# A change to a kernel

A Trainium2 kernel in raw Bass. Each change is traced through the code before it is run; then its result is given, and at the end why.

## The inputs

From the reference program:

~~~python
kernel_name = 'mk_seq_preln_d1_jaxref_r8_926a77'
_drawn_inputs = setup_inputs
def setup_inputs(seed: int=0):
    np.random.seed(seed)
    _w = jnp.asarray
    def _L0_attn_setup():
        import jax, jax.numpy as jnp
        import numpy as np
        HIDDEN = 256
        HEADS = 32
        HEAD_DIM = HIDDEN // HEADS
        MAX_POS = 64
        TABLE = 2 * MAX_POS - 1
        def _rel_bias(rel_pos, seq_len):
            pos = jnp.arange(seq_len)
            rel = pos[None, :] - pos[:, None] + (MAX_POS - 1)
            rel = jnp.clip(rel, 0, TABLE - 1)
            return rel_pos[rel].mean(axis=-1)
        key = jax.random.key(seed)
        k = jax.random.split(key, 6)
        B, S = (16, 64)
        return {'hidden_states': jax.random.normal(k[0], (B, S, HIDDEN), dtype=jnp.float32), 'wq': jax.random.normal(k[1], (HIDDEN, HIDDEN), dtype=jnp.float32) * 0.02, 'wk': jax.random.normal(k[2], (HIDDEN, HIDDEN), dtype=jnp.float32) * 0.02, 'wv': jax.random.normal(k[3], (HIDDEN, HIDDEN), dtype=jnp.float32) * 0.02, 'wo': jax.random.normal(k[4], (HIDDEN, HIDDEN), dtype=jnp.float32) * 0.02, 'rel_pos': jax.random.normal(k[5], (TABLE, HEAD_DIM), dtype=jnp.float32)}
    _L0_attn_in = _L0_attn_setup()
    def _L0_ffn_setup():
        import jax, jax.numpy as jnp
        import numpy as np
        GROUP_SIZE = 64
        def ternary_quant(w_fp32, g=GROUP_SIZE):
            w = w_fp32.astype(jnp.bfloat16)
            w_g = w.reshape(-1, g)
            scale = jnp.clip(jnp.mean(jnp.abs(w_g), axis=-1, keepdims=True), 1e-08, None)
            q = jnp.clip(jnp.round(w_g / scale), -1, 1)
            w_hat = (q * scale).reshape(w.shape)
            return w + jax.lax.stop_gradient(w_hat - w)
        def rms_norm(x):
            eps = jnp.finfo(x.dtype).eps.astype(jnp.float32)
            xf = x.astype(jnp.float32)
            inv = jax.lax.rsqrt(jnp.mean(xf * xf, axis=-1, keepdims=True) + eps)
            return (xf * inv).astype(x.dtype)
        key = jax.random.key(seed)
        k1, k2, k3 = jax.random.split(key, 3)
        B, S, D = (2, 256, 256)
        H = 4 * D
        x = jax.random.normal(k1, (B, S, D), dtype=jnp.float32).astype(jnp.bfloat16)
        w_gate_up = jax.random.normal(k2, (2 * H, D), dtype=jnp.float32) * 0.02
        w_proj = jax.random.normal(k3, (D, H), dtype=jnp.float32) * 0.02
        return {'x': x, 'w_gate_up': w_gate_up, 'w_proj': w_proj}
    _L0_ffn_in = _L0_ffn_setup()
    _d = {'L0_attn_hidden_states': _L0_attn_in['hidden_states'], 'L0_attn_wq': _L0_attn_in['wq'], 'L0_attn_wk': _L0_attn_in['wk'], 'L0_attn_wv': _L0_attn_in['wv'], 'L0_attn_wo': _L0_attn_in['wo'], 'L0_attn_rel_pos': _L0_attn_in['rel_pos'], 'L0_ffn_w_gate_up': _L0_ffn_in['w_gate_up'], 'L0_ffn_w_proj': _L0_ffn_in['w_proj']}
    _x0 = _d['L0_attn_hidden_states']
    _d['L0_attn_hidden_states'] = jax.random.normal(jax.random.fold_in(jax.random.key(seed), 1), (8, 512, 256), dtype=_x0.dtype)
    del _x0
    return _d
def setup_inputs(seed=0):
    import zlib
    import numpy as np
    out = dict(_drawn_inputs(seed))
    spreads = {}
    factors = {'L0_attn_wq': 8.0,
     'L0_attn_wk': 8.0,
     'L0_attn_wv': 8.0,
     'L0_attn_wo': 8.0,
     'L0_attn_rel_pos': 8.0}
    for name, (base, spread) in spreads.items():
        noise = np.random.default_rng([zlib.crc32(name.encode()), seed]).standard_normal(out[name].shape)
        drawn = base * np.exp(spread * noise) if base else spread * noise
        out[name] = jnp.asarray(drawn.astype(out[name].dtype))
    for name, factor in factors.items():
        out[name] = (out[name] * factor).astype(out[name].dtype)
    return out
~~~

## The kernel

This version passes the check below. Parts that the changes do not touch are left out, as marked.

~~~python
import concourse.bass as bass
from concourse import mybir
from contextlib import ExitStack
F32 = mybir.dt.float32
BF16 = mybir.dt.bfloat16
F16 = mybir.dt.float16
ALU = mybir.AluOpType
ACT = mybir.ActivationFunctionType
AX = mybir.AxisListType
P = 128
B, S, D = 8, 512, 256
H, HD = 32, 8
T = S // P
C = D // P
GH = 4
GB = H // GH
NG = B * GB
# ... lines 18 to 24 left out
PARTS = 3
# ... lines 26 to 31 left out
FT = 2 * FF // P
# ... lines 33 to 36 left out
NT = B * T
FIRST_BANKS = (0, 1, 4, 5)
R0 = S - MAX_POS
N_GU = FT // 4
# ... lines 41 to 48 left out
def least(q, step, u, n):
    return q * step + u >= n if isinstance(q, int) else True
def below(q, step, u, n, count):
    return q * step + u + n < count if isinstance(q, int) else True
# ... lines 53 to 68 left out
def build(nc, x, wq_t, wk_t, wv_t, wo_t, rel, rel_rev, w_gu, w_p, eye, anti, hot_c, far_hi, far_lo, key_rows, out):
    with ExitStack() as ctx:
# ... lines 71 to 77 left out
        d["ctx_scr"] = scratch("ctx_scr", [B * H, HD, S], F32)
        d["inv_scr"] = scratch("inv_scr", [B * H, S], F32)
        for name in ("wq", "wk", "wv", "wo"):
            d[name] = sb(name, [P, C, D])
# ... lines 82 to 88 left out
        d["w_hat_p"] = sb("w_hat_p", [P, C, FF], BF16)
        d["w_guT"] = sb("w_guT", [P, C, 2 * FF], BF16)
        d["w_pT"] = sb("w_pT", [P, FF // P, D], BF16)
        d["ps"] = ctx.enter_context(nc.psum_tensor("ps", [P, 8, S], F32))
# ... lines 93 to 135 left out
def build_projections(nc, d, x, wq_t, wk_t, wv_t, wo_t, rel, rel_rev, w_gu, w_p, eye, anti, hot_c,
                      far_hi, far_lo, key_rows):
    ps, v_all = d["ps"], d["v_all"]
    WB = 3 * D
    NQ = WB // QG
    with ExitStack() as ctx:
# ... lines 142 to 147 left out
        xnT = sb("xnT", [P, 2, C, S])
# ... lines 149 to 201 left out
        v_done = sem("v_done")
# ... lines 203 to 208 left out
        flip_done = sem("flip_done")
        flip_copied = sem("flip_copied")
# ... lines 211 to 217 left out
        def transposes(pe, q, u):
# ... lines 219 to 222 left out
            for c in range(C):
# ... lines 224 to 226 left out
        with nc.Block() as block:
            @block.sync
            def _(sp):
# ... lines 230 to 276 left out
                def body(q, u):
                    b = 2 * q + u
                    if below(q, 2, u, 2, B):
                        load(q + 1, u)
                    if isinstance(q, int) and b >= B - 2:
                        for a in range(4):
                            sp.wait_ge(parts_out[a], 16 * PARTS)
                        load_operands(sp, d, b - (B - 2), b - (B - 2))
# ... lines 285 to 291 left out
                    if below(q, 2, u, 2, B):
                        load_raw(q + 1, u)
                    if isinstance(q, int) and b == 0:
                        shifted_rows()
                    if isinstance(q, int) and b == 1:
                        static_rows()
                span(sp, B, 2, body)
            @block.gpsimd
            def _(pool):
# ... lines 301 to 323 left out
                def body(q, u):
                    reset()
                    if below(q, 2, u, 1, B):
                        roots(q + u, 1 - u)
                    ternary(q, u)
                span(pool, B, 2, body)
            @block.vector
            def _(dve):
# ... lines 332 to 376 left out
                def split_qk(q, u, a, step):
# ... lines 378 to 383 left out
                    elif step == 1:
                        landed("rest")
                        mark(nc.vector.tensor_copy(split[:, a, 1, :], rest[:, v, :]), "second part")
                    else:
                        landed("second part")
# ... lines 389 to 412 left out
                norm(0, 0)
                bias_means()
                def body(q, u):
                    if not (isinstance(q, int) and q == 0 and u == 0):
                        reset()
                    more = below(q, 2, u, 1, B)
                    if more:
                        moments(q + u, 1 - u)
                    if least(q, 2, u, 1):
                        dve.wait_ge(parts_ready, 4 * (2 * q + u))
                    if more:
                        step_of_signs = lambda step: signs(q, u, step)
                    else:
                        step_of_signs = lambda step: None
                        for step in range(5):
                            signs(q, u, step)
                    split_qk(q, u, 0, 0)
                    step_of_signs(0)
                    split_qk(q, u, 0, 1)
                    step_of_signs(1)
                    split_qk(q, u, 0, 2)
                    if more:
                        norm(q + u, 1 - u)
                    split_qk(q, u, 1, 0)
                    step_of_signs(2)
                    split_qk(q, u, 1, 1)
                    step_of_signs(3)
                    split_qk(q, u, 1, 2)
                    dve.wait_ge(parts_ready, 4 * (2 * q + u) + 1)
                    split_qk(q, u, 2, 0)
                    step_of_signs(4)
                    split_qk(q, u, 2, 1)
                    dve.wait_ge(parts_ready, 4 * (2 * q + u) + 2)
                    split_qk(q, u, 3, 0)
                    split_qk(q, u, 2, 2)
                    split_qk(q, u, 3, 1)
                    split_qk(q, u, 3, 2)
                    if isinstance(q, int) and 2 * q + u == 1:
                        far_bias()
                span(dve, B, 2, body)
                dve.wait_ge(v_copied, T * B)
                nc.vector.memset(ps[:, 6, :], 0.0)
            @block.scalar
            def _(act):
                def copy_T(q, u):
                    b = 2 * q + u
                    for c in range(C):
                        act.wait_ge(xT_done, 2 * b + c + 1)
                        nc.scalar.copy(xnT[:, u, c, :], ps[:, c, :]).then_inc(xT_copied, 1)
                def raw(q, u):
                    b = 2 * q + u
                    act.wait_ge(raw_in[u], 32 * q + 32)
                    if least(q, 2, u, 1):
                        act.wait_ge(sign_ready, b)
                    if least(q, 2, u, 2):
                        act.wait_ge(hat_ready, b - 1)
                    nc.scalar.copy(w_bf[:, u], w_raw[:, u, :]).then_inc(raw_parts, 1)
                    nc.scalar.activation(w_abs[:], w_raw[:, u, :], ACT.Abs).then_inc(raw_parts, 1)
                    nc.scalar.activation(w_sgn[:], w_raw[:, u, :], ACT.Sign).then_inc(raw_parts, 1)
                def bias_rows(step):
                    left, middle, right = slice(0, R0), slice(R0, R0 + TABLE), slice(R0 + TABLE, EXT)
                    if step == 0:
                        act.wait_ge(beta_ready, 1)
                        nc.scalar.copy(ext[:, left], beta[:, 0, 0:1].broadcast_to([1, R0]))
                        nc.scalar.copy(ext[:, middle], beta[:, 0, :])
                        nc.scalar.copy(ext[:, right], beta[:, 0, TABLE - 1:TABLE].broadcast_to([1, EXT - R0 - TABLE]))
                    elif step == 1:
                        nc.scalar.copy(ext_parts[:, :, left], beta_parts[:, :, 0:1].broadcast_to([1, PARTS, R0]))
                    elif step == 2:
                        nc.scalar.copy(ext_parts[:, :, middle], beta_parts[:])
                        nc.scalar.copy(ext_parts[:, :, right],
                                       beta_parts[:, :, TABLE - 1:TABLE].broadcast_to([1, PARTS, EXT - R0 - TABLE]))
                    else:
                        nc.scalar.copy(ends[:, 0, :], beta_parts[:, :, 0])
                        nc.scalar.copy(ends[:, 1, :], beta_parts[:, :, TABLE - 1]).then_inc(ext_ready, 1)
                def turned_table():
                    for n in range(4):
                        act.wait_ge(flip_done, n // 2 + 1)
                        nc.scalar.copy(toepf[:, HALF * n:HALF * n + HALF],
                                       ps[:, 6 + n % 2, D:D + HALF]).then_inc(flip_copied, 1)
# ... lines 493 to 499 stand in the diff
                        nc.scalar.copy(d["bias_q"][row:row + 32, qt, lo:hi], toepf[row:row + 32, base + lo:base + hi])
                copy_T(0, 0)
                raw(0, 0)
                def body(q, u):
                    b = 2 * q + u
                    for a in range(4):
                        act.wait_ge(qk_done, 4 * b + a + 1)
                        if least(q, 2, u, 1):
                            act.wait_ge(parts_out[a], 16 * PARTS * b)
                        nc.scalar.activation(split[:, a, 0, :], ps[:, 2 + a, :], ACT.Copy,
# ... lines 510 to 524 stand in the diff
                span(act, B, 2, body)
            @block.tensor
            def _(pe):
                pe.wait_ge(id_in, 16)
                transposes(pe, 0, 0)
                pe.wait_ge(wts_in, 64)
                def body(q, u):
                    b = 2 * q + u
                    pe.wait_ge(xT_copied, 2 * b + 2)
                    for a in range(4):
                        w = d[("wq", "wk")[a // 2]]
                        if least(q, 2, u, 1):
                            pe.wait_ge(parts_ready, 4 * b + a - 3)
                        for c in range(C):
                            last = nc.tensor.matmul(ps[:, 2 + a, :], w[:, c, P * (a % 2):P * (a % 2) + P],
                                                    xnT[:, u, c, :], start=(c == 0), stop=(c == C - 1))
# ... lines 541 to 546 stand in the diff
                        for c in range(C):
# ... lines 548 to 554 stand in the diff
                        for n in range(4):
                            if n == 2:
                                pe.wait_ge(flip_copied, 2)
                            last = nc.tensor.matmul(ps[:, 6 + n % 2, D:D + HALF], anti32[:],
                                                    toep[:, HALF * n:HALF * n + HALF], start=True, stop=True)
                            if n % 2:
                                last.then_inc(flip_done, 1)
                span(pe, B, 2, body)
def ahead(q, u, n):
    return q + (u + n) // NBUF, (u + n) % NBUF
def feed_forward(nc, d, x, out, ctx):
    ps, w_guT, w_pT = d["ps"], d["w_guT"], d["w_pT"]
    NF = FF // P
    def sb(name, shape, dt=F32):
        return ctx.enter_context(nc.sbuf_tensor(name, shape, dt))
    def sem(name):
        return ctx.enter_context(nc.semaphore(name))
    cT = sb("cT", [P, 4, C, P])
    inv_sums = sb("inv_sums", [P, 4, C, P])
    xr = sb("xr", [P, 4, D])
    y = sb("y", [P, 4, D])
    ys = sb("ys", [P, D])
    x_hl = sb("x_hl", [P, 2, 2, D], F16)
    x_T = sb("x_T", [P, 2, 4, P], F16)
    sil = sb("sil", [P, FF])
    hh = sb("hh", [P, 2, FF])
    squares = sb("squares", [P, FF])
    sq_sum = sb("sq_sum", [P, 2])
    h_hi = sb("h_hi", [P, 2, FF], F16)
    h_lo = sb("h_lo", [P, 2, FF], F16)
    h_T = sb("h_T", [P, 2, NF, P], F16)
    o_sb = sb("o_sb", [P, 2, D])
    stats = sb("stats2", [P, 6])
    mean_var = sb("mean_var2", [P, 2, 2])
    consts = sb("consts2", [P, 4])
    var_eps = sb("var_eps2", [P, 1])
    root = sb("root", [P, 1])
    rstd = sb("rstd2", [P, 2])
    ms_eps = sb("ms_eps", [P, 1])
    inv = sb("inv", [P, 2])
    in_done = [sem(f"tile_in{u}") for u in range(4)]
    own = sem("ffn_own")
    pool_own = sem("ffn_pool_own")
    var_ready = sem("var_ready2")
    rstd_ready = sem("rstd_ready2")
    c_ready = sem("c_ready")
    wo_done = sem("wo_done")
    y_ready = sem("y_ready")
    xs_ready = sem("xs_ready")
    xt_done = sem("xt_done")
    xt_copied = sem("xt_copied")
    gate_done = sem("gate_done")
    up_done = sem("up_done")
    silu_done = sem("silu_done")
    h_ready = sem("h_ready")
    sq_done = sem("sq_done")
    inv_ready = sem("inv_ready")
    hi_ready = sem("hi_ready")
    lo_ready = sem("lo_ready")
    ht_done = sem("ht_done")
    ht_copied = sem("ht_copied")
    down_done = sem("down_done")
    o_ready = sem("o_ready")
    o_out = [sem("o_out0"), sem("o_out1")]
    wo_ps = ps[:, 0, 0:D]
    down_ps = ps[:, 1, D:2 * D]
    x_ps = ps[:, 1, 0:D].bitcast(F16).rearrange("p (j i) -> p j i", i=P)
    h_ps = [ps[:, 6 + a, :].bitcast(F16).rearrange("p (j i) -> p j i", i=P) for a in range(2)]
    def sync(sp):
        def load(q, u):
            if least(q, 4, u, 4):
                sp.wait_ge(y_ready, 4 * q + u - 3)
            for c in range(C):
                heads = d["ctx_scr"][bass.ds(H * q + (H // C) * c, H // C)]
                sp.dma_start(cT[:, u, c, :], heads[:, :, P * u:P * u + P]).then_inc(in_done[u], 16)
                inv = d["inv_scr"][bass.ds(H * q + (H // C) * c, H // C), P * u:P * u + P]
                sp.dma_start(inv_sums[:, u, c, :], inv.unsqueeze(1).broadcast_to([H // C, HD, P])
                             ).then_inc(in_done[u], 16)
            sp.dma_start(xr[:, u, :], x[q, P * u:P * u + P, :]).then_inc(in_done[u], 16)
        def store(q, u):
# ... lines 635 to 638 left out
        def others(all_stored):
            def body(q, u):
                if below(q, 4, u, 4, NT):
                    if not isinstance(q, int):
# ... lines 643 to 678 left out
    def vector(dve):
# ... lines 680 to 734 left out
        def others(last_inverses):
            def body(q, u):
                reset()
                hidden(q, u)
                if isinstance(q, int) and 4 * q + u == 0:
# ... lines 740 to 791 left out
    def tensor(pe):
        def project(q, u):
# ... lines 794 to 797 left out
            for c in range(C):
                last = nc.tensor.matmul(wo_ps, cT[:, u, c, :], d["wo"][:, c, :],
                                        start=(c == 0), stop=(c == C - 1))
            last.then_inc(wo_done, 1)
        def transpose_x(q, u):
# ... lines 803 to 808 left out
            for a in range(2):
                for c in range(C):
# ... lines 811 to 825 left out
        def transpose_h(q, u):
            t = 4 * q + u
            for a, (part, ready) in enumerate(((h_hi, hi_ready), (h_lo, lo_ready))):
# ... lines 829 to 831 left out
                for j in range(NF):
                    last = nc.tensor.transpose(h_ps[a][:, j, :], part[:, u % 2, P * j:P * j + P], d["id_16"][:])
# ... lines 834 to 851 left out
        def others(banks_free):
            def body(q, u):
# ... lines 854 to 856 left out
                if isinstance(q, int) and 4 * q + u == 1:
# ... lines 858 to 869 left out
def attention(nc, d, ctx, next_stage):
    ps, v_all, bias_q, hot, near_t = d["ps"], d["v_all"], d["bias_q"], d["hot"], d["near_t"]
# ... lines 872 to 912 left out
    def sync(sp):
# ... lines 914 to 946 left out
        def body(q, u):
            if isinstance(q, int) and NBUF * q + u == 0:
                load_operands(sp, d, NBUF - 1, NBUF - 1)
                for a in range(4):
                    sp.wait_ge(d["parts_out"][a], 16 * PARTS * B)
# ... lines 952 to 959 left out
            if isinstance(q, int) and q > 0:
# ... lines 961 to 990 left out
    def vector(dve):
        link, reset, _, _ = make_link(dve, own)
        def split_max(q, u, step):
            g = NBUF * q + u
            n = GH * T
            part = [max_parts[:, u % 2, n * a:n * a + n] for a in range(PARTS)]
            if step == 0:
# ... lines 998 to 1003 left out
                nc.vector.tensor_scalar(part[0], row_max[:, u % 2, :], -1.0, None, ALU.mult).then_inc(own, 1)
            elif step == 1:
                dve.wait_ge(own, 1)
                nc.vector.scalar_tensor_tensor(out=max_rest[:], in0=row_max[:, u % 2, :], scalar=-1.0,
                                               in1=part[0], op0=ALU.mult, op1=ALU.subtract).then_inc(own, 1)
            elif step == 2:
                dve.wait_ge(own, 2)
                nc.vector.tensor_copy(part[1], max_rest[:]).then_inc(own, 1)
            else:
                dve.wait_ge(own, 3)
                nc.vector.tensor_tensor(part[2], max_rest[:], part[1], ALU.subtract).then_inc(maxp_ready, 1)
        def invert(q, u):
            dve.wait_ge(sums_in[u % 2], 16 * GH * (2 * q + u // 2 + 1))
            if least(q, NBUF, u, 2):
                dve.wait_ge(inv_out[u % 2], 16 * (2 * q + u // 2))
            nc.vector.reciprocal(inv_sb[:, u % 2, :], sums_sb[:, u % 2, :]).then_inc(inv_ready, 1)
        def near_bias(q, u, kt):
            lo, hi = window(kt)
            dve.wait_ge(raw_done, T * (NBUF * q + u) + kt + 1)
            near = ps[:, 2 + BY_DVE, lo:hi]
            nc.vector.tensor_tensor(near, near, bias_k[:, kt, 0:hi - lo], ALU.add).then_inc(near_added, 1)
        def maxima(q, u, first=False):
            v = u % 2
            if least(q, NBUF, u, 1):
                dve.sem_clear(s_done[1 - v])
            for i in range(GH * T):
                dve.wait_ge(s_done[v], i + 1)
                bank = FIRST_BANKS[i % 4] if first else i % 2
                last = nc.vector.tensor_tensor_reduce(out=ps[:, bank, :], in0=ps[:, bank, :],
                                                      in1=bias_q[:, i % T, :], scale=1.0, scalar=-3.0e38,
                                                      op0=ALU.add, op1=ALU.max,
                                                      accum_out=row_max[:, v, i:i + 1])
                last.then_inc(s_maxed, 1)
                if i % T == 0 and not first:
                    near_bias(*ahead(q, u, -2), i // T)
                if i in (1, 2, 3, 4) and least(q, NBUF, u, 1):
                    split_max(*ahead(q, u, -1), i - 1)
                if i == 8 and least(q, NBUF, u, 4):
                    invert(*ahead(q, u, -4))
        maxima(0, 0, first=True)
        maxima(0, 1, first=True)
        dve.wait_ge(bias_copied, 1)
        def body(q, u):
            if below(q, NBUF, u, 2, NG):
                maxima(*ahead(q, u, 2))
            else:
                if NBUF * q + u == NG - 2:
                    for step in range(4):
                        split_max(NG // NBUF - 1, NBUF - 1, step)
                if NBUF * q + u == NG - 1:
                    invert(q, 0)
                    invert(q, 1)
                    first_norms(0)
                for kt in range(T):
                    near_bias(q, u, kt)
                    if NBUF * q + u == NG - 1 and kt >= 1:
                        first_norms(kt)
        first_norms, feed_forward_others = ff_vector(dve)
        span(dve, NG, NBUF, body)
        invert(NG // NBUF - 1, 2)
        feed_forward_others(lambda: invert(NG // NBUF - 1, 3))
    def scalar(act):
        def copy_max(q, u):
            g = NBUF * q + u
            act.wait_ge(maxT_done, g + 1)
            if least(q, NBUF, u, 2):
                act.wait_ge(max_in[u % 2], 16 * PARTS * (2 * q + u // 2))
            nc.scalar.copy(max_rows[:, u % 2, :], ps[0:PARTS * GH * T, 7, 0:P]).then_inc(maxr_ready, 1)
        def copy_ctx(q, u):
            g = NBUF * q + u
            act.wait_ge(pv_done, T * (g + 1))
            if least(q, NBUF, u, 2):
                act.wait_ge(ctx_out[u % 2], 16 * GH * (2 * q + u // 2))
                act.wait_ge(sums_in[u % 2], 16 * GH * (2 * q + u // 2))
            nc.scalar.copy(ctx_sb[:, u % 2, :], ps[:, 6, :]).then_inc(ctx_ready, 1)
        act.wait_ge(ones_ready, 1)
        for kt in range(T):
            act.wait_ge(bias_done, kt // 2 + 1)
            for j in range(4):
                lo, hi, _ = strip(4 * kt + j)
                off = lo - window(kt)[0]
                last = nc.scalar.copy(bias_k[32 * j:32 * j + 32, kt, off:off + hi - lo],
                                      ps[32 * j:32 * j + 32, 2 + kt // 2,
                                         2 * P * (kt % 2) + off:2 * P * (kt % 2) + off + hi - lo])
        last.then_inc(bias_copied, 1)
        for n in range(N_GU + C):
            act.wait_ge(hat_T, n + 1)
            bank = ps[:, 2 + n % 2, :].bitcast(BF16)
            if n < N_GU:
                dst = d["w_guT"][:, :, 4 * P * n:4 * P * n + 4 * P].rearrange("p c (a i) -> p c a i", a=4)
                for c in range(C):
                    last = nc.scalar.copy(dst[:, c], bank.rearrange("p (a c i) -> p c a i", c=C, i=P)[:, c])
                last.then_inc(hat_copied, 1)
# ... lines 1097 to 1104 stand in the diff
                for pair in range(2):
                    act.wait_ge(st_done, 8 * g + 2 * kt + pair + 1)
                    if pair == 1:
                        act.wait_ge(near_added, T * g + kt + 1)
                    if pair == 0 and (least(q, NBUF, u, 1) or kt >= 2):
                        act.wait_ge(pv_done, T * g + kt - 1)
                    bank = 2 + 2 * pair
                    nc.scalar.activation(probs[:, kt % 2, 2 * pair:2 * pair + 2, :],
                                         ps[:, bank:bank + 2, :], ACT.Exp).then_inc(exp_done, 1)
                if kt == 0 and least(q, NBUF, u, 1):
                    copy_ctx(*ahead(q, u, -1))
                if kt == 1 and below(q, NBUF, u, 1, NG):
                    copy_max(*ahead(q, u, 1))
        span(act, NG, NBUF, body)
        first_copy, feed_forward_others = ff_scalar(act)
        first_copy()
        copy_ctx(NG // NBUF - 1, NBUF - 1)
        feed_forward_others()
    def tensor(pe):
        def weights_T(n, part):
            if part == 0:
                if n >= 2:
# ... lines 1127 to 1140 stand in the diff
            h, qt = i // T, i % T
            if i == 0:
                pe.wait_ge(ops_in[u], 96 * q + 96)
            n = 4 if first else 2
            if least(q, NBUF, u, 1) or i >= n:
                pe.wait_ge(s_maxed, GH * T * g + i - n + 1)
            nc.tensor.matmul(ps[:, FIRST_BANKS[i % 4] if first else i % 2, :], q_op[0:S_ROWS, u, h, P * qt:P * qt + P],
                             k_op[0:S_ROWS, u, h, :], start=True, stop=True).then_inc(s_done[u % 2], 1)
        def max_T(q, u):
            g = NBUF * q + u
            pe.wait_ge(maxp_ready, g + 1)
            if least(q, NBUF, u, 1):
                pe.wait_ge(maxr_ready, g)
            nc.tensor.matmul(ps[0:PARTS * GH * T, 7, 0:P], max_parts[:, u % 2, :], d["id_bf"][:],
                             start=True, stop=True).then_inc(maxT_done, 1)
        def shifted(q, u, kt, pair, between):
            g = NBUF * q + u
            if kt == 0 and pair == 0:
                pe.wait_ge(max_in[u % 2], 16 * PARTS * (2 * q + u // 2 + 1))
            if least(q, NBUF, u, 1) or kt >= 1:
                pe.wait_ge(exp_done, 8 * g + 2 * kt + pair - 1)
            for h in (2 * pair + 1, 2 * pair):
                last = nc.tensor.matmul(ps[:, 2 + h, :], k_op[0:ALL_ROWS, u, h, P * kt:P * kt + P],
                                        q_op[0:ALL_ROWS, u, h, :], start=True, stop=(h == BY_DVE),
                                        skip_group_check=True)
                if h == BY_DVE:
                    last.then_inc(raw_done, 1)
            if kt == T - 1 and pair == 1:
                last.then_inc(qk_used, 1)
            between()
            for h in (2 * pair, 2 * pair + 1):
                if h == BY_DVE:
                    continue
                for j in range(4):
                    lo, hi, off = strip(4 * kt + j)
                    last = nc.tensor.matmul(ps[32 * j:32 * j + 32, 2 + h, lo:hi], hot[:],
                                            near_t[:, off:off + hi - lo], start=False, stop=True,
                                            skip_group_check=True)
            last.then_inc(st_done, 1)
        def values(q, u, kt):
            g = NBUF * q + u
            pe.wait_ge(exp_done, 8 * g + 2 * kt + 2)
            if kt == 0:
                pe.wait_ge(v_ready, g + 1)
                if least(q, NBUF, u, 1):
                    pe.wait_ge(ctx_ready, g)
            for h in range(GH):
                last = nc.tensor.matmul(ps[32 * h:32 * h + VW, 6, :], v_st[:, u % 2, kt, h, :],
                                        probs[:, kt % 2, h, :], start=(kt == 0), stop=(kt == T - 1),
                                        skip_group_check=True)
            last.then_inc(pv_done, 1)
        pe.wait_ge(d["rows_in"], 32)
        for kt in range(T):
            for j in range(4):
                lo, hi, off = strip(4 * kt + j)
                col = 2 * P * (kt % 2) + lo - window(kt)[0]
                last = nc.tensor.matmul(ps[32 * j:32 * j + 32, 2 + kt // 2, col:col + hi - lo], hot[:],
                                        near_t[:, off:off + hi - lo], start=True, stop=True,
# ... lines 1199 to 1209 stand in the diff
        pe.wait_ge(s_maxed, 2 * GH * T)
        def body(q, u):
            more = below(q, NBUF, u, 2, NG)
            for kt in range(T):
                def score(i):
                    if more:
                        scores(*ahead(q, u, 2), 4 * kt + i)
                for pair in range(2):
                    shifted(q, u, kt, pair, lambda: score(pair))
                score(2)
                if kt >= 1:
                    values(q, u, kt - 1)
                elif least(q, NBUF, u, 1):
                    values(*ahead(q, u, -1), T - 1)
                score(3)
                if kt == 1 and below(q, NBUF, u, 1, NG):
                    max_T(*ahead(q, u, 1))
                if kt >= 1 and isinstance(q, int) and NBUF * q + u == NG - 1:
                    if kt == 1:
                        pe.wait_ge(s_maxed, GH * T * NG)
                    first_products(kt - 1)
        first_products, feed_forward_others = ff_tensor(pe)
        span(pe, NG, NBUF, body)
        values(NG // NBUF - 1, NBUF - 1, T - 1)
        def banks_free():
            pe.wait_ge(ctx_ready, NG)
            pe.wait_ge(maxr_ready, NG)
        feed_forward_others(banks_free)
    return sync, gpsimd, vector, scalar, tensor
def kernel(**inputs):
    import numpy as np
    import concourse.bacc as bacc
    from concourse.bass_utils import run_bass_kernel_spmd
    a = {k: np.ascontiguousarray(v) for k, v in inputs.items()}
    arrays = {}
    def regroup(w):
        return np.ascontiguousarray(w.T.reshape(D, GB, GH, HD).transpose(0, 1, 3, 2).reshape(D, D))
    rel = a["L0_attn_rel_pos"]
    blk = np.arange(KB)
    row_kb = np.tile(blk, PARTS)
    q_blk = np.arange(S) // 32
    f32 = np.float32
    arrays["x"] = a["L0_attn_hidden_states"]
    arrays["wq_t"] = regroup(a["L0_attn_wq"])
    arrays["wk_t"] = regroup(a["L0_attn_wk"])
    arrays["wv_t"] = np.ascontiguousarray(a["L0_attn_wv"].T)
    arrays["wo_t"] = np.ascontiguousarray(a["L0_attn_wo"].T)
    arrays["rel"] = rel.reshape(1, TABLE * HD)
    arrays["rel_rev"] = np.ascontiguousarray(rel[::-1]).reshape(1, TABLE * HD)
    arrays["w_gu"] = a["L0_ffn_w_gate_up"]
    arrays["w_p"] = a["L0_ffn_w_proj"]
    arrays["eye"] = np.eye(P, dtype=f32)
    arrays["anti"] = np.ascontiguousarray(np.eye(P, dtype=f32)[::-1])
    arrays["hot_c"] = np.tile(np.eye(32, dtype=f32)[::-1], (PARTS, 1))
    arrays["far_hi"] = (q_blk[None, :] <= row_kb[:, None] - 3).astype(f32)
    arrays["far_lo"] = (q_blk[None, :] >= row_kb[:, None] + 3).astype(f32)
    arrays["key_rows"] = np.concatenate([(q_blk[None, :] == row_kb[:, None]).astype(f32),
                                         np.ones((PARTS, S), f32)])
    nc = bacc.Bacc("TRN2", target_bir_lowering=False, num_devices=1)
    aps = [nc.dram_tensor(f"in_{n}", v.shape, F32, kind="ExternalInput").ap() for n, v in arrays.items()]
    out = nc.dram_tensor("out_0", (B, S, D), F32, kind="ExternalOutput").ap()
    build(nc, *aps, out)
    r = run_bass_kernel_spmd(nc, [{f"in_{n}": v for n, v in arrays.items()}], core_ids=[0])
    return r.results[0]["out_0"]
~~~

## The check

Each version is built for the chip and then run in the instruction-level simulator with its race detector on. The run must end, and the outputs must be finite and agree with the reference within bounds. A version can fail by a data race, a semaphore race, a deadlock, NaN or inf, wrong values, a read of memory that it has not written, or a refusal by the build. The simulator fills memory that was never written with NaN and refuses most reads of bytes that still belong to an earlier tile.

## Change 1, to the kernel above

~~~diff
--- before.py
+++ after.py
@@ -493,7 +493,7 @@
                 def near_bias(first):
                     act.wait_ge(flip_copied, 4)
                     act.wait_ge(bias_zero, 1)
-                    for qb in (first, first + 1):
+                    for qb in range(first, first + 4):
                         lo, hi = max(0, qb - 2) * 32, min(KB, qb + 3) * 32
                         qt, row = qb // 4, 32 * (qb % 4)
                         base = S - P - P * qt
@@ -510,15 +510,15 @@
                                              scale=(HD ** -0.5, 1.0)[a // 2]).then_inc(head_part, 1)
                         if isinstance(q, int) and b == 0:
                             bias_rows(a)
-                        if isinstance(q, int) and b >= B - 2:
-                            near_bias(8 * (b - (B - 2)) + 2 * a)
+                        if isinstance(q, int) and b == B - 1:
+                            near_bias(4 * a)
                     if below(q, 2, u, 1, B):
                         copy_T(q + u, 1 - u)
                     for t in range(T):
                         act.wait_ge(v_done, 4 * b + t + 1)
                         nc.scalar.copy(v_all[:, bass.ds(GB * b, GB), t, :],
                                        ps[:, 6 + t % 2, 0:D].rearrange("p (g c) -> p g c", g=GB)).then_inc(v_copied, 1)
-                    if isinstance(q, int) and b == 1:
+                    if isinstance(q, int) and b == B - 2:
                         turned_table()
                     if below(q, 2, u, 1, B):
                         raw(q + u, 1 - u)
@@ -541,6 +541,8 @@
                         last.then_inc(qk_done, 1)
                     if below(q, 2, u, 1, B):
                         transposes(pe, q + u, 1 - u)
+                    if isinstance(q, int) and b == B - 1:
+                        pe.wait_ge(flip_copied, 4)
                     for t in range(T):
                         if least(q, 2, u, 1) or t >= 2:
                             pe.wait_ge(v_copied, 4 * b + t - 1)
@@ -548,7 +550,7 @@
                             last = nc.tensor.matmul(ps[:, 6 + t % 2, 0:D], xnT[:, u, c, P * t:P * t + P],
                                                     d["wv"][:, c, :], start=(c == 0), stop=(c == C - 1))
                         last.then_inc(v_done, 1)
-                    if isinstance(q, int) and b == 1:
+                    if isinstance(q, int) and b == B - 2:
                         pe.wait_ge(toep_in, n_toep)
                         pe.wait_ge(rel_in, 16 * 7)
                         pe.wait_ge(v_copied, 4 * b + 4)
@@ -1097,8 +1099,7 @@
             else:
                 nc.scalar.copy(d["w_pT"][:, :, P * (n - N_GU):P * (n - N_GU) + P],
                                bank.rearrange("p (j i) -> p j i", i=P)).then_inc(hat_copied, 1)
-            if n == 4:
-                copy_max(0, 0)
+        copy_max(0, 0)
         def body(q, u):
             g = NBUF * q + u
             for kt in range(T):
@@ -1127,14 +1128,14 @@
                     pe.wait_ge(hat_copied, n - 1)
                 else:
                     pe.wait_ge(bias_copied, 1)
-            for j in (2 * part, 2 * part + 1):
+            for j in range(4 * part, 4 * part + 4):
                 if n < N_GU:
                     src = d["w_hat_gu"][:, 4 * n + j // C, P * (j % C):P * (j % C) + P]
                 else:
                     src = d["w_hat_p"][:, n - N_GU, P * j:P * j + P]
                 last = nc.tensor.transpose(ps[:, 2 + n % 2, :].bitcast(BF16)[:, P * j:P * j + P], src,
                                            d["id_bf"][:])
-            if part == 3:
+            if part == 1:
                 last.then_inc(hat_T, 1)
         def scores(q, u, i, first=False):
             g = NBUF * q + u
@@ -1199,11 +1200,13 @@
                                         skip_group_check=True)
             if kt % 2:
                 last.then_inc(bias_done, 1)
+        slots = [6 + 3 * k // 2 for k in range(2 * (N_GU + C))]
         for g in range(2):
             for i in range(GH * T):
                 scores(0, g, i, first=True)
-                if i % 5 < 4 and i < 15:
-                    weights_T(3 * g + i // 5, i % 5)
+                if GH * T * g + i in slots:
+                    k = slots.index(GH * T * g + i)
+                    weights_T(k // 2, k % 2)
                 if g == 1 and i == 9:
                     max_T(0, 0)
         pe.wait_ge(hat_copied, N_GU + C)
~~~

### Trace

1. The hunks, in the order of the diff.
 - H1: ACT `near_bias(first)` covers four query blocks instead of two (`toepf` to `bias_q`).
 - H2: ACT calls `near_bias(4 * a)` only at b == B - 1. `turned_table()` moves from b == 1 to b == B - 2 (banks 6 and 7, columns D up; `flip_done`, `flip_copied`).
 - H3: PE gains `wait_ge(flip_copied, 4)` before the value loop of b == B - 1.
 - H4: PE's flip matmuls move from b == 1 to b == B - 2.
 - H5: ACT `copy_max(0, 0)` moves from after n == 4 to after the whole copy loop (bank 7, `maxT_done`, `maxr_ready`).
 - H6: each `weights_T` part does four transposes, and the increment is on part 1 (banks 2 and 3, `hat_T`).
 - H7: `slots` places the twelve parts among the 32 first scores.

2. H1 and H2, coverage. Before: b = 6 gave first = 0, 2, 4, 6 and b = 7 gave 8, 10, 12, 14, two blocks each. Now b = 7 gives first = 0, 4, 8, 12 with four each. Both give qb 0..15 exactly once. The last is qb = 15: qt 3, row 96, lo = 13 * 32 = 416, hi = min(KB, 18) * 32, base = 512 - 128 - 384 = 0. The formulas are unchanged, so no new index arises.

3. Is `toepf` complete when `near_bias` reads it? ACT at b = 6 runs `turned_table`, whose four copies each carry `.then_inc(flip_copied, 1)`. At b = 7 `near_bias` starts with `act.wait_ge(flip_copied, 4)`, a real completion wait on the same engine. `act.wait_ge(bias_zero, 1)` also stays, so the zeroing still precedes. The increment of `bias_zero` is not printed, but the need now comes later than before. The readers of `bias_q` are in the attention vector stream, after this block.

4. Does the moved condition fire? B - 2 = 6 is q = 3, u = 0. The old code used `isinstance(q, int) and b >= B - 2` on ACT to cover all sixteen query blocks, so the last q is an integer. ACT and PE now test the same b == 6, and the producer and the consumer match.

5. H4 at b = 6. PE waits for `toep_in`, `rel_in` and `v_copied` at 4 * 6 + 4 = 28, which is every value copy of batches 0..6. ACT performs those 28 copies before it enters `turned_table`, so PE can pass.
 - n = 0 goes to bank 6 and n = 1 to bank 7, then `flip_done` = 1.
 - ACT copies n = 0 and 1, so `flip_copied` = 2.
 - PE passes `wait_ge(flip_copied, 2)`, writes n = 2 and 3, and `flip_done` = 2.
 - ACT copies both, so `flip_copied` = 4.
 There is no circle. The table DMAs are issued from `shifted_rows()` at SP's b = 0, fed by `bias_rows` at ACT's b = 0. Its body is left out, but its issue point precedes b = 6.

6. Can the value matmuls of b = 7 meet ACT's flip copies in banks 6 and 7? They use columns 0:D against D up, in the same banks and partitions. The Trainium skill's PSUM page says that such a pair collides even on disjoint columns, so an order is needed. At b = 7, t = 0 waits for `v_copied` >= 27, which was reached before the flips. That alone would not order it.
 In the old place, b = 2's values followed `transposes` of batch 3. The norm for batch 3 runs in DVE's b = 2 body after `split_qk(q, u, 0, 2)`, hence after ACT's first b = 2 head part. At b = 7 there is no next transpose. H3 inserts `pe.wait_ge(flip_copied, 4)` just before the t loop, and that covers all four reads.

7. Could H3's wait hang? It needs ACT to finish `turned_table` of b = 6, which needs only PE's flips, issued earlier on the PE queue. PE's b = 7 qk loop waits for `parts_ready` 25..28. Those come from DVE's splits of b = 6, fed by ACT head parts issued before `turned_table`. `xT_copied` 16 comes from `copy_T` at ACT's b = 6, also before it. `raw` for batch 7 now follows `turned_table` on ACT, but none of PE's flip waits depends on it. Progress is assured on the printed lines.

8. DVE's `wait_ge(v_copied, T * B)` = 32, then memset of bank 6. The copies of b = 7 follow the flip copies on ACT, and they depend on PE values issued after `flip_copied` = 4. All bank 6 users are finished.

9. With the flips gone from b = 1, what of PE at b = 2? Nothing stands in banks 6 and 7 except values. t = 0 waits for `v_copied` 7, which is batch 1's t = 2 copy of bank 6; t = 1 waits for 8, bank 7. Those waits suffice without the flips. The body of `far_bias` is left out, and no printed line ties it to them.

10. H6 and H7 arithmetic. w_gate_up has 2048 rows, so FF = 1024, FT = 16 and N_GU = 4; with C = 2 there are six weight groups, twelve parts. `6 + 3 * k // 2` gives 6, 7, 9, 10, 12, 13, 15, 16, 18, 19, 21, 22. All are distinct and below 32, so every part runs once. Parts 0 and 1 cover j = 0..3 and 4..7, the same eight blocks as before, and part 1 is the last, so `hat_T` counts 1..6.

11. Banks 2 and 3. n = 0 and 1 take the `bias_copied` branch, after ACT's bias reads. n = 2 at slot 12 needs `hat_copied` >= 1 (group 0, same bank 2). n = 3 at slot 15 needs 2, and n = 5 at slot 21 needs 4. ACT copies group n after `hat_T` n + 1, with nothing between. The `if part == 0` wait still precedes both halves. The first scores use banks 0, 1, 4, 5, disjoint from these.

12. H5: is there a circle between `copy_max` and PE? `max_T(0, 0)` is issued at score 16 + 9 = 25, after slot 22. It waits for `maxp_ready` 1 from DVE's `split_max(0, 0)`, at i = 1..4 of `maxima(0, 1)`, which need scores 17..20. The scores' `s_maxed` waits do not involve ACT. ACT reaches `copy_max` after all six groups, whose transposes precede `max_T`. PE's later `wait_ge(hat_copied, 6)` is met before ACT blocks there. `shifted` of group 0 needs `max_in[0]`, which follows `maxr_ready` 1; ACT supplies it without needing `shifted`.
 `max_T(1)` waits for `maxr_ready` >= 1, so the bank 7 read is finished before its overwrite. ACT copies maxima in the order 0, 1, 2, and the count stays g + 1.

13. Operands: PE writes PSUM, and ACT reads PSUM or SBUF. No new shape or space appears. `slots` is host Python.

14. Weighing: no fault is found. The riskiest new overlap is ACT's flip copies at b = 6 against PE's batch 7 values in banks 6 and 7, and `pe.wait_ge(flip_copied, 4)` closes it. What remains is the unseen bodies, `far_bias` and the table DMAs. The forecast is that this version passes.

Verdict before the run: it passes the check (chance of passing: 92 in 100).

### Result

The version passed the check.

## Why change 1 passed

A near version failed with a data race:

~~~text
PsumBankConflict: PSUM bank conflict (core 0): Activation READ(ps) and the earlier PE WRITE(ps) both use PSUM bank 6, partitions 0-31, and nothing orders them: the earlier instruction is PE instruction #190 and engine Activation is only synchronized with PE instructions through #180.
Prior Instruction I-1488 :  PE Matmult out=[dt.float32@ps_set+3072:[[4096, 128], [1, 256]]] in=[dt.float32@wv_set+256:[[512, 128], [1, 256]], dt.float32@xnT_set+1536:[[2048, 128], [1, 128]]] start_tensor_calc=False stop_tensor_calc=True tile_size=(128, 128) tile_position=(0, 0)  update:S[v_done]++1
[cut]
~~~

From that version to this one:

~~~diff
--- before.py
+++ after.py
@@ -542,4 +542,6 @@
                     if below(q, 2, u, 1, B):
                         transposes(pe, q + u, 1 - u)
+                    if isinstance(q, int) and b == B - 1:
+                        pe.wait_ge(flip_copied, 4)
                     for t in range(T):
                         if least(q, 2, u, 1) or t >= 2:
@@ -1199,10 +1201,11 @@
             if kt % 2:
                 last.then_inc(bias_done, 1)
+        slots = [6 + 3 * k // 2 for k in range(2 * (N_GU + C))]
         for g in range(2):
             for i in range(GH * T):
                 scores(0, g, i, first=True)
-                k = 2 * (GH * T * g + i - 6) / 3
-                if k >= 0 and round(k) < 2 * (N_GU + C) and (GH * T * g + i) % 3 != 2:
-                    weights_T(round(k) // 2, round(k) % 2)
+                if GH * T * g + i in slots:
+                    k = slots.index(GH * T * g + i)
+                    weights_T(k // 2, k % 2)
                 if g == 1 and i == 9:
                     max_T(0, 0)
~~~

The easiest place to break was banks 6 and 7 in the last projection batch. At b == B - 2 = 6, `turned_table()` on Activation reads `ps[:, 6 + n % 2, D:D + HALF]`. PE's next values, at b = 7, write `ps[:, 6 + t % 2, 0:D]`: other columns, but the same bank and partitions, which the skill's PSUM page counts as a collision.

The value loop's own wait at t = 0 is `v_copied` >= 4 * 7 - 1 = 27. The flip matmuls had already waited for 28, so it orders nothing. `transposes` is not called at b = 7. The added `pe.wait_ge(flip_copied, 4)` makes all four flip copies complete first.

The near version lacks that wait. Its message names a PE write to bank 6 (offset 3072 = 6 * 512) from `xnT` offset 1536, which is u = 1, c = 1, t = 0, updating `v_done`. That fits batch 7's first value tile; the Activation read is likely a flip copy, since its instruction is not printed.

The other differing hunk is inert: both forms put parts 0..11 at 6, 7, 9, 10, 12, 13, 15, 16, 18, 19, 21, 22. The move of `copy_max(0, 0)` behind the weight copies closes no circle, because all twelve parts precede `max_T(0, 0)` at score 25.

On a chip. No chip run of this version is shown, and a pass in the simulator leaves that open.

The trace in hindsight. The forecast was right. Step 6 decided it: it recounted the `v_copied` threshold as 27, saw that it was met before the flips, noted the missing transposes at b = 7 and closed the gap with the added wait. The near version's message confirms that hazard. Step 6's account of what ordered the old place rests on the left-out bodies of `transposes` and `split_qk` step 0; steps 2 and 4 rest on the unseen `span` for a static last q, step 9 on `far_bias`, and step 5 on the table DMAs. The pass bears out steps 2, 4, 5 and 9 for the simulator only; it does not show what ordered the old place.

To carry over. When PSUM work moves to the trip before the last of a loop, check whether a guarded call such as `transposes`, absent in the last trip, was what carried the order in its old place, and recount whether the remaining semaphore wait was already satisfied.
